# Placement of the node-sum evacuation and of the `u` matmuls within the software-pipelined edge loop of a GNN layer

A Trainium2 kernel in raw Bass, reviewed for correctness before it was run.

## The reference

~~~python
import numpy as np
import jax
import jax.numpy as jnp
def _softmax(x, axis=-1):
    return jax.nn.softmax(x, axis=axis)
def _gelu(x):
    return jax.nn.gelu(x, approximate=True)
def _silu(x):
    return jax.nn.silu(x)
def _sigmoid(x):
    return jax.nn.sigmoid(x)
def _layernorm(x, axis=-1, eps=1e-05):
    m = jnp.mean(x, axis=axis, keepdims=True)
    v = jnp.var(x, axis=axis, keepdims=True)
    return (x - m) / jnp.sqrt(v + eps)
def _scatter_add(tgt, idx, src, axis=0):
    return tgt.at[idx].add(src)
def _segment_sum(src, seg, n):
    return jax.ops.segment_sum(src, seg, n)
kernel_name = 'mk_gnn_preln_d1_gnn_r8_7c8c53'
def setup_inputs(seed: int=0):
    np.random.seed(seed)
    _w = jnp.asarray
    def _rec_inputs():
        import jax
        import jax.numpy as jnp
        _gk = jax.random.key(seed)
        x = -0.0005121 + 1.001 * jax.random.normal(jax.random.fold_in(_gk, 1), (6250, 64), jnp.float32)
        src = jax.random.randint(jax.random.fold_in(_gk, 2), (200000,), 0, 6250, jnp.int32)
        dst = jnp.minimum((6250 * jax.random.uniform(jax.random.fold_in(_gk, 3), (200000,)) ** 2.0).astype(jnp.int32), 49999)
        _o = jnp.argsort(dst, stable=True)
        src = src[_o]
        dst = dst[_o]
        edge_attr_64 = 0.000189758 + 1.00013 * jax.random.normal(jax.random.fold_in(_gk, 12), (200000, 64), jnp.float32)
        return (x, src, dst, edge_attr_64)
    x, src, dst, edge_attr_64 = _rec_inputs()
    def _L0_gnn_setup():
        import jax, jax.numpy as jnp
        import numpy as np
        N_NODES = 6250
        N_EDGES = 100000
        D_NODE = 64
        HID = 64
        N_TGT = 64
        def _init_linear(key, fan_in, fan_out):
            kw, kb = jax.random.split(key)
            bound = 1.0 / np.sqrt(fan_in)
            W = jax.random.uniform(kw, (fan_in, fan_out), minval=-bound, maxval=bound, dtype=jnp.float32)
            b = jax.random.uniform(kb, (fan_out,), minval=-bound, maxval=bound, dtype=jnp.float32)
            return (W, b)
        key = jax.random.key(seed)
        ks = jax.random.split(key, 8)
        x = jax.random.normal(ks[0], (N_NODES, D_NODE), dtype=jnp.float32)
        edge_index = jax.random.randint(ks[1], (2, N_EDGES), 0, N_NODES, dtype=jnp.int64)
        edge_attr = jax.random.normal(ks[2], (N_EDGES, HID), dtype=jnp.float32)
        u = jax.random.normal(ks[3], (1, 16), dtype=jnp.float32)
        batch = jnp.zeros((N_NODES,), dtype=jnp.int64)
        W1a, b1a = _init_linear(ks[4], D_NODE + HID, HID)
        W1b, b1b = _init_linear(ks[5], HID, HID)
        W2a, b2a = _init_linear(ks[6], D_NODE + HID, HID)
        W2b, b2b = _init_linear(ks[7], HID, N_TGT)
        return {'x': x, 'edge_index': edge_index, 'edge_attr': edge_attr, 'u': u, 'batch': batch, 'W1a': W1a, 'b1a': b1a, 'W1b': W1b, 'b1b': b1b, 'W2a': W2a, 'b2a': b2a, 'W2b': W2b, 'b2b': b2b}
    _L0_gnn_all = _L0_gnn_setup()
    _L0_gnn_in = {k: v for k, v in _L0_gnn_all.items() if k in ('u', 'W1a', 'b1a', 'W1b', 'b1b', 'W2a', 'b2a', 'W2b', 'b2b')}
    del _L0_gnn_all
    return {'x': x, 'src': src, 'dst': dst, 'edge_attr_64': edge_attr_64, 'L0_gnn_u': _L0_gnn_in['u'], 'L0_gnn_W1a': _L0_gnn_in['W1a'], 'L0_gnn_b1a': _L0_gnn_in['b1a'], 'L0_gnn_W1b': _L0_gnn_in['W1b'], 'L0_gnn_b1b': _L0_gnn_in['b1b'], 'L0_gnn_W2a': _L0_gnn_in['W2a'], 'L0_gnn_b2a': _L0_gnn_in['b2a'], 'L0_gnn_W2b': _L0_gnn_in['W2b'], 'L0_gnn_b2b': _L0_gnn_in['b2b']}
def reference(x, src, dst, edge_attr_64, L0_gnn_u, L0_gnn_W1a, L0_gnn_b1a, L0_gnn_W1b, L0_gnn_b1b, L0_gnn_W2a, L0_gnn_b2a, L0_gnn_W2b, L0_gnn_b2b):
    import jax
    import jax.numpy as jnp
    def _L0_gnn_ref(x, edge_index, edge_attr, u, batch, W1a, b1a, W1b, b1b, W2a, b2a, W2b, b2b):
        import jax, jax.numpy as jnp
        import numpy as np
        N_NODES = 6250
        N_EDGES = 100000
        D_NODE = 64
        HID = 64
        N_TGT = 64
        def _init_linear(key, fan_in, fan_out):
            kw, kb = jax.random.split(key)
            bound = 1.0 / np.sqrt(fan_in)
            W = jax.random.uniform(kw, (fan_in, fan_out), minval=-bound, maxval=bound, dtype=jnp.float32)
            b = jax.random.uniform(kb, (fan_out,), minval=-bound, maxval=bound, dtype=jnp.float32)
            return (W, b)
        row, col = (edge_index[0], edge_index[1])
        msg = jnp.concatenate([x[col], edge_attr], axis=1)
        msg = jnp.maximum(msg @ W1a + b1a, 0.0) @ W1b + b1b
        summed = jax.ops.segment_sum(msg, row, num_segments=x.shape[0])
        counts = jax.ops.segment_sum(jnp.ones((row.shape[0],), msg.dtype), row, num_segments=x.shape[0])
        agg = summed / jnp.maximum(counts, 1.0)[:, None]
        h = jnp.concatenate([x, agg], axis=1)
        out = jnp.maximum(h @ W2a + b2a, 0.0) @ W2b + b2b
        return out
    edge_index = jnp.stack([src, dst])
    batch0 = jnp.zeros((6250,), jnp.int32)
    h = jnp.maximum(_layernorm(x, axis=-1), 0.0)
    x = x + _L0_gnn_ref(h, edge_index, edge_attr_64, L0_gnn_u, batch0, L0_gnn_W1a, L0_gnn_b1a, L0_gnn_W1b, L0_gnn_b1b, L0_gnn_W2a, L0_gnn_b2a, L0_gnn_W2b, L0_gnn_b2b)
    return x
_drawn_inputs = setup_inputs
def setup_inputs(seed=0):
    import zlib
    import numpy as np
    out = dict(_drawn_inputs(seed))
    spreads = {}
    factors = {'edge_attr_64': 8.0,
     'L0_gnn_W1a': 6.748,
     'L0_gnn_b1a': 8.0,
     'L0_gnn_W1b': 2.915,
     'L0_gnn_b1b': 5.064,
     'L0_gnn_b2a': 5.473}
    for name, (base, spread) in spreads.items():
        noise = np.random.default_rng([zlib.crc32(name.encode()), seed]).standard_normal(out[name].shape)
        drawn = base * np.exp(spread * noise) if base else spread * noise
        out[name] = jnp.asarray(drawn.astype(out[name].dtype))
    for name, factor in factors.items():
        out[name] = (out[name] * factor).astype(out[name].dtype)
    return out
~~~

## The kernel before

This version deadlocked:

~~~text
DeadlockException: Deadlock detected!
simulate(): machine quiescent with 39 timeline(s) still parked — deadlock:
  core 0 I-10440: parked on DeviceAcquire { device: Engine { engine: PE, component: WAIT_STAGE }, role: OTHER, parts: DeviceParts { mask: 65535, mode: 0 } }
  core 0 I-10440: parked on SemWait { wait: SyncWait { sync_type: semaphore, id: 176, ant_name: Some("u_ready"), wait_mode: sem_ge_imm, wait_value: Some(9), wait_reg: None }, receive_overhead_ns: 29 }
  core 0 I-10441: parked on DeviceAcquire { device: Engine { engine: PE, component: WAIT_STAGE }, role: OTHER, parts: DeviceParts { mask: 65535, mode: 0 } }
  core 0 I-10443: parked on DeviceAcquire { device: Engine { engine: PE, component: WAIT_STAGE }, role: OTHER, parts: DeviceParts { mask: 65535, mode: 0 } }
  core 0 I-10445: parked on DeviceAcquire { device: Engine { engine: PE, component: WAIT_STAGE }, role: OTHER, parts: DeviceParts { mask: 65535, mode: 0 } }
  core 0 I-10448: parked on DeviceAcquire { device: Engine { engine: PE, component: WAIT_STAGE }, role: OTHER, parts: DeviceParts { mask: 65535, mode: 0 } }
  core 0 I-1898: parked on SemWait { wait: SyncWait { sync_type: semaphore, id: 193, ant_name: Some("sidx_ready"), wait_mode: sem_ge_imm, wait_value: Some(10), wait_reg: None }, receive_overhead_ns: 8 }
  core 0 I-396: parked on SemWait { wait: SyncWait { sync_type: semaphore, id: 184, ant_name: Some("z_d"), wait_mode: sem_ge_imm, wait_value: Some(15), wait_reg: None }, receive_overhead_ns: 0 }
[cut]
~~~

Parts that the change does not touch are left out, as marked.

~~~python
import concourse.bass as bass
from concourse import mybir
from contextlib import ExitStack
N_NODES, D, N_EDGES = 6250, 64, 200000
P = 128
TPG = 6
SUB = 3
SIDES = TPG // SUB
PAIRS_G = TPG // 2
NPG = 4
GE = P * TPG
GROUPS = -(-N_EDGES // GE)
ROWG = 4
ROWP = -(-(GROUPS + ROWG) // ROWG)
ALL = ROWP * ROWG
EDGES = ALL * GE
COLS = EDGES // P
BUCKETS = 10
UNITS = 5
PLACES = P // SIDES
BLOCKS = BUCKETS // SIDES
MACRO = 5
PER = BUCKETS // MACRO
NT = BUCKETS * UNITS
REAL = NT * P
NTURNS = -(-NT // NPG)
NTP = NTURNS * NPG
ROWS = REAL + P
TRASH = REAL
LOCAL = UNITS * P
W = D + 1
R = W + 1
BW = UNITS * W
PAD_NODE = N_NODES
TABLES = 3
LAG = 2
SR = 4
DR = 2
WIN = P // 3
START = 8
EPS = 1e-5
CONSTS = 14
POWER_STEP = 1 << 23
FIRST_POWER = (127 + 60) * POWER_STEP
SHIFT = 1.5 * 2.0 ** 23
FIRST = (1, 0, 1, 0, 0)
BODY = (1, 1, 1, 1, 0) * 2
LAST = (1, 0, 1, 0, 0)
MACROS = 29
TURNS = (MACROS - 1) // 2
DENSE = MACROS * MACRO
SPARSE = sum(FIRST) + TURNS * sum(BODY) + sum(LAST)
DG = DENSE + 1
DT = DG * TPG
FILLS = (((0, 0), (0, 1)), ((0, 2), (0, 3)), ((1, 0), (0, 4)), ((1, 1), (1, 2)), ((1, 3), (1, 4)))
CNT, DIG = D, W
MID = D + 4
LOW = MID + D
RW = LOW + D
PARTS = (0, MID, LOW)
# ... lines 61 to 68 left out
WCOLS = C_B2A + 1
PAIRS = NPG // 2
HALF = PAIRS * P
X_PARTS = [(0, 4), (4, NTURNS)]
P_PARTS = [(0, 6), (6, NTURNS - 2), (NTURNS - 2, NTURNS)]
CHUNKS = [(0, 1), (1, 3), (3, 6), (6, 9), (9, NTURNS)]
OUT_PARTS = [(0, 8), (8, NTURNS - 1), (NTURNS - 1, NTURNS)]
# ... lines 76 to 79 left out
def cols(m, n):
    return m * NPG, min(n * NPG, NT)
class Count:
    def __init__(self, base, per=0, turn=None):
        self.base, self.per, self.turn = base, per, turn
    def plus(self, k):
        return Count(self.base + k, self.per, self.turn)
    def times(self, k, more=0):
        return self.base * k + more if self.turn is None else self.turn * (self.per * k) + (self.base * k + more)
    def value(self, more=0):
        return self.times(1, more)
    def mod(self, n):
        assert self.per % n == 0
        return self.base % n
    def div(self, n):
        assert self.per % n == 0
        return Count(self.base // n, self.per // n, self.turn)
def cycles(eng, cycle):
    s = Count(0)
# ... lines 99 to 101 left out
    with eng.Fori(0, TURNS) as i:
        s = Count(s.base, sum(BODY), i)
        for q, n in enumerate(BODY):
            cycle(s, n, Count(MACRO + q, len(BODY), i), True, True)
            s = s.plus(n)
    s = Count(SPARSE - sum(LAST))
    for q, n in enumerate(LAST):
        cycle(s, n, Count(DENSE + q), False, True)
        s = s.plus(n)
def gnn_kernel(nc, x, e_t, src_col, dst_col, src_row, dst_row, weights, row_biases, out):
    f32, i32, i16, bf16 = mybir.dt.float32, mybir.dt.int32, mybir.dt.int16, mybir.dt.bfloat16
    ALU, ACT, AX = mybir.AluOpType, mybir.ActivationFunctionType, mybir.AxisListType
    assert DENSE + SPARSE == GROUPS and GROUPS + 2 <= ALL and DG * TPG <= COLS and 2 * D == P and N_NODES < REAL
    assert N_NODES % NT == 0 and max(*FIRST, *BODY, *LAST) == 1
    with ExitStack() as ctx:
        def sb(name, shape, dt=f32):
            return ctx.enter_context(nc.sbuf_tensor(name, shape, dt))
        def pb(name, shape, dt=f32):
            return ctx.enter_context(nc.psum_tensor(name, shape, dt))
        def sem(name):
            return ctx.enter_context(nc.semaphore(name))
        def sems(names):
            return [sem(name) for name in names.split()]
        p_table = nc.dram_tensor("p_table", [REAL, 3 * D], bf16).ap()
        ids = nc.dram_tensor("ids", [ALL, 2, GE], i16).ap()
        bases = nc.dram_tensor("bases", [1, ALL * SIDES], i32).ap()
        sums = [nc.dram_tensor(f"sums{k}", [ROWS, W], f32).ap() for k in range(TABLES)]
# ... lines 129 to 147 left out
        stat = sb("stat", [P, 3, NTP])
        ht = sb("ht", [P, NTURNS * HALF])
        stage = sb("stage", [P, max(5 * 2 * HALF, COLS + TPG * RW)])
        rank = sb("rank", [P, 2 * DT])
# ... lines 152 to 156 left out
        AREA = MACRO * BUCKETS * RW + BUCKETS * LOCAL // 2 + GE // 2
# ... lines 158 to 167 left out
        ROWW = ROWG * GE
# ... lines 169 to 218 left out
        S, DN = 0, 1
        RING = [SR, DR]
# ... lines 221 to 252 left out
        READS = (1, 3)
        def number(kind, g):
            return g.plus(0 if kind == DN else DENSE)
        def pipelined(eng, stages, straight=False):
            far = max(lead for lead, _ in stages)
            def step(b, t, peeled=False):
                for lead, stage in stages:
                    if not peeled or 0 <= t + lead < NTURNS:
                        stage((b + lead) % 2, t + lead)
            for t in range(-far, NTURNS if straight else 0):
                step(t % 2, t, peeled=True)
            if straight:
                return
            pairs = (NTURNS - far) // 2
            with eng.Fori(0, pairs) as i:
                for b in range(2):
                    step(b, i * 2 + b)
            for t in range(2 * pairs, NTURNS):
                step(t % 2, t, peeled=True)
        with nc.Block() as block:
            @block.sync
            def _(sp):
# ... lines 275 to 304 left out
                def load_windows(kind, g, bases_of):
                    slot = g.mod(RING[kind])
                    for side, base in enumerate(bases_of):
                        sp.dma_start(wp[kind][0:3 * WIN, slot, side, :], pieces[bass.ds(base, 3 * WIN), :]).then_inc(wp_in[kind][slot], 16)
                initial = [(k, Count(s)) for k in (S, DN) for s in range(RING[k])]
                for kind, g in initial:
# ... lines 311 to 343 left out
                refill(DN, Count(0))
                def cycle(s, n, t, routes, sums_too):
                    if not routes:
                        return
                    for k in range(n):
                        refill(S, s.plus(k + 1))
                    refill(DN, t.plus(1))
                cycles(sp, cycle)
                for kind, last in ((S, SPARSE - sum(LAST) + SR + 1), (DN, DENSE + DR + 1)):
                    for s in range(RING[kind]):
                        loads = len(range(s, last, RING[kind]))
                        for ring, each in ((et_in, 16), (wp_in, 16 * SIDES), (ids_in, 32 if kind == S else 16)):
                            sp.wait_ge(ring[kind][s], loads * each)
                sp.wait_ge(sums_done, 1)
                sp.wait_ge(summed, done(PER * DENSE))
                def load_sums(c, m, n):
                    a, b = (k * W for k in cols(m, n))
# ... lines 361 to 381 left out
            def _(pool):
                nc.gpsimd.memset(ident[:], 0.0).then_inc(consts_ready, 1)
                nc.gpsimd.iota(power_i[:], pattern=[[0, 1]], base=FIRST_POWER, channel_multiplier=-POWER_STEP).then_inc(consts_ready, 1)
                nc.gpsimd.iota(trash_i[:], pattern=[[0, 1]], base=TRASH, channel_multiplier=1).then_inc(consts_ready, 1)
                nc.gpsimd.iota(wlane_i[:], pattern=[[0, 1]], base=0, channel_multiplier=1).then_inc(consts_ready, 1)
                nc.gpsimd.iota(iota_i, pattern=[[1, LOCAL]], base=1, channel_multiplier=0).then_inc(consts_ready, 1)
                nc.gpsimd.memset(xs[:, NT:NTP, :], 0.0).then_inc(consts_ready, 1)
                pool.wait_ge(consts_ready, 6)
                nc.gpsimd.affine_select(out=ident[:], in_=ident[:], compare_op=ALU.not_equal, fill=1.0, base=0,
                                        pattern=[[-1, P]], channel_multiplier=1).then_inc(consts_ready, 1)
                nc.gpsimd.tensor_scalar(limit[:], power_i[:].bitcast(f32), 2.5, None, ALU.mult).then_inc(consts_ready, 1)
# ... lines 393 to 398 left out
                pool.wait_ge(ones_ready, 2)
                nc.gpsimd.affine_select(out=earlier, in_=ones[:], compare_op=ALU.is_ge, fill=0.0, base=-1,
                                        pattern=[[1, P]], channel_multiplier=-1).then_inc(consts_ready, 1)
                def zero(k):
# ... lines 403 to 429 left out
                def scatter(g):
# ... lines 431 to 433 left out
                    for k in range(TPG):
                        tile = Count(g.base * TPG + k, g.per * TPG, g.turn)
                        t, before = tile.mod(TABLES), tile.div(TABLES)
                        pool.wait_ge(scattered[t], before.times(16, 16))
# ... lines 438 to 450 left out
                with pool.If(fit == 1):
                    def cycle(s, n, t, routes, sums_too):
                        for k in range(n):
                            scatter(s.plus(k))
# ... lines 455 to 457 left out
                with pool.Else():
# ... lines 459 to 469 left out
                    def scatter_any(before, index, rows):
                        each = TPG // TABLES
                        for k in range(TPG):
# ... lines 473 to 475 left out
                            scatter_rows(k, t, index[:, k:k + 1], rows(k))
                    def cycle(s, n, t, routes, sums_too):
                        ended = Count(s.base + min(t.base, DENSE), s.per + t.per, t.turn)
                        for k in range(1, n + 1):
                            if s.per or s.base + k < SPARSE:
                                fetch(S, s.plus(k))
                        if routes:
# ... lines 483 to 506 left out
                nc.gpsimd.tensor_tensor(xs[:], xs[:], b2b, ALU.add).then_inc(xb_ready, 1)
                pool.wait_ge(summed, done(PER * DENSE))
                for k in range(TABLES):
                    nc.gpsimd.memset(tab[k][:, NT * W:NTP * W], 0.0).then_inc(xb_ready, 1)
                pool.wait_ge(xb_ready, 1 + TABLES)
                pool.sem_inc(pool_sum, START)
                with pool.Fori(0, NTURNS) as m:
                    part = bass.ds(m * (NPG * W), NPG * W)
                    pool.wait_ge(tables_in, done(m + 1))
                    nc.gpsimd.tensor_tensor(tab[1][:, part], tab[1][:, part], tab[2][:, part], ALU.add).then_inc(pool_sum, 1)
            @block.scalar
            def _(act):
# ... lines 519 to 555 left out
                def main(fit):
                    def split(kind, g, r):
                        if r == 0 and not fit:
                            act.wait_ge(zsum_ready[kind], done(g.times(3, 3)))
                        else:
# ... lines 561 to 569 left out
                    def keep_routed(t, f):
# ... lines 571 to 581 left out
                        if f == 0:
                            act.wait_ge(dense_ended, done(t.value()))
                        if not tiles:
                            act.wait_ge(routed_ready, done(t.times(len(FILLS), f)))
                            act.sem_inc(routed_ready, 1)
                            return
                        nc.scalar.activation(dsame[:, tiles[0]:tiles[-1] + 1, :], bank[:, 0:len(tiles), :], ACT.Copy).then_inc(routed_ready, 1)
                    def u_keep(i):
                        act.wait_ge(u_raw, done(i + 1))
                        nc.scalar.activation(ht[:, bass.ds(i * HALF, HALF)], l2_ps[i % 2][:, 0:HALF], ACT.Identity,
                                             bias=wts[:, C_B2A:C_B2A + 1]).then_inc(u_ready, 1)
                    def cycle(s, n, t, routes, sums_too):
                        if n:
                            keep_rows(s)
                        if n and (s.per or s.base + 1 < SPARSE):
                            split(S, s.plus(1), 0)
                        if routes:
                            for f in range(len(FILLS)):
                                keep_routed(t, f)
                            for r in range(3):
                                split(DN, t.plus(1), r)
                        if not sums_too:
                            for i in range(3 * t.base, min(3 * t.base + 3, NTURNS)):
                                u_keep(i)
                    split(S, Count(0), 0)
# ... lines 607 to 629 left out
            def _(dve):
# ... lines 631 to 650 left out
                by_group = row_i[0].rearrange("p (r c) -> p r c", r=ROWG * SIDES)
                step(nc.vector.tensor_reduce(glow[:, 0, :], by_group, AX.X, ALU.min))
                nc.vector.tensor_scalar(glow_i[:], glow[:, 0, :], float(REAL - WIN), 3.0, ALU.min, ALU.mult).then_inc(bases_ready, 1)
                def of(m, k):
                    return stat[:, k, bass.ds(m * NPG, NPG)]
# ... lines 656 to 731 left out
                nc.vector.scalar_tensor_tensor(out=digits[:, :, :, 0], in0=by_tile(bucket), scalar=-float(UNITS), in1=by_tile(column),
                                               op0=ALU.mult, op1=ALU.add)
                step(nc.vector.tensor_scalar(digits[:, :, :, 1], by_tile(lane), 1.0, None, ALU.add))
                dve.wait_ge(flag_ready, 1)
                dve.wait_ge(src_ready, 2)
                def hot(kind, g):
                    slot = g.mod(RING[kind])
                    dve.wait_ge(ids_in[kind][slot], g.div(SR).times(32, 32) if kind == S else g.div(DR).times(16, 16))
                    dst = ids_s[:, slot, 1, :] if kind == S else ids_d[:, slot, :]
                    for k in range(SIDES):
                        half = slice(k * SUB * P, (k + 1) * SUB * P)
                        ins = nc.vector.tensor_scalar(hots[kind][:, g.mod(2), half], dst[:, half],
                                                      basew[:, bass.ds(number(kind, g).times(SIDES, k), 1)], None, ALU.is_equal)
                    ins.then_inc(hot_ready[kind], 1)
                def same_src(g):
                    dve.wait_ge(comb_ready, done(g.value(-1)))
                    for k in range(TPG):
                        ins = nc.vector.tensor_scalar(same[:, g.mod(2), k, :], ids_s[:, g.mod(SR), 0, k * P:(k + 1) * P],
                                                      srcf[:, bass.ds(number(S, g).times(TPG, k), 1)], None, ALU.is_equal)
                    ins.then_inc(same_ready, 1)
                def split_rows(g):
                    dve.wait_ge(split_ready[S], done(g.value(1)))
                    for r in range(2):
                        at = PARTS[r]
                        if r:
                            dve.wait_ge(parts_ready, done(g.times(2, 1)))
                        nc.vector.tensor_tensor(r3[S][:, :, PARTS[r + 1]:PARTS[r + 1] + D], r3[S][:, :, at:at + D],
                                                halves(S)[:, :, at:at + D], ALU.subtract).then_inc(parts_ready, 1)
                def pick_first(g):
                    b, slot = g.mod(2), g.mod(SR)
                    dve.wait_ge(rows_ready, done(g.value(1)))
                    nc.vector.scalar_tensor_tensor(out=pick[:, b, :], in0=vv[:, slot, :, W], scalar=limit[:, 0:1],
                                                   in1=src_t[:, bass.ds(number(S, g).times(TPG), TPG)], op0=ALU.is_lt,
                                                   op1=ALU.mult).then_inc(pick_ready, 1)
                    dve.wait_ge(pick_ready, done(g.value(1)))
                    dve.wait_ge(groups_ended, done(g.value(1 - SR)))
                    nc.vector.tensor_scalar(sidx[:, slot, :], pick[:, b, :], trash[:, 0:1], None, ALU.add).then_inc(sidx_ready, 1)
                def slots(t):
                    dve.wait_ge(routing, done(t.times(len(FILLS))))
                    nc.vector.tensor_copy(r3[DN][:, :, DIG:DIG + 2],
                                          digits.rearrange("p k g c -> p k (g c)")[:, :, bass.ds(t.times(2), 2)])
                    for k in range(TPG):
                        ins = nc.vector.tensor_scalar(oh1[:, k, :], iota[:], pos[:, bass.ds(t.value(k * DG), 1)], None, ALU.is_equal)
                    ins.then_inc(slots_ready, 1)
                def locals_of(n):
                    macro, k = n.div(MACRO), n.mod(MACRO)
                    dve.wait_ge(routed_ready, done(macro.times(len(FILLS) * MACRO, len(FILLS) * MACRO)))
                    rows = routed[:, macro.mod(2), PER * k:PER * (k + 1), :, :]
                    nc.vector.scalar_tensor_tensor(out=local[:, n.mod(2), :].rearrange("p (b g) -> p b g", b=PER), in0=rows[:, :, :, DIG],
                                                   scalar=float(P), in1=rows[:, :, :, DIG + 1],
                                                   op0=ALU.mult, op1=ALU.add).then_inc(local_ready, 1)
                def nodes(n, h):
                    dve.wait_ge(local_ready, done(n.value(1)))
                    for g in range(h * MACRO, (h + 1) * MACRO):
                        nc.vector.tensor_scalar(oh2[:, g, :], iota[:], local[:, n.mod(2), g:g + 1], None,
                                                ALU.is_equal).then_inc(nodes_ready, 1)
                def add_sums(n, h):
                    first = (PER * n.mod(MACRO) + h) * BW
                    dve.wait_ge(summing, done(n.times(BUCKETS, MACRO * (h + 1))))
                    part = dense[:, first:first + BW]
                    nc.vector.tensor_tensor(part, l2_ps[h][:, 0:BW], part, ALU.add).then_inc(summed, 1)
                def fast():
                    def cycle(s, n, t, routes, sums_too):
                        now = t.plus(-MACRO)
                        if sums_too:
                            if now.per or now.base > 0:
                                add_sums(now.plus(-1), 1)
                            nodes(now, 1)
                        if n:
                            pick_first(s)
                        if n and (s.per or s.base + 2 < SPARSE):
                            hot(S, s.plus(2))
                            same_src(s.plus(2))
                        if n and (s.per or s.base + 1 < SPARSE):
                            split_rows(s.plus(1))
                        if sums_too:
                            add_sums(now, 0)
                        if routes:
                            slots(t.plus(1))
                            hot(DN, t.plus(2))
                        if now.per or -1 <= now.base < DENSE - 1:
                            locals_of(now.plus(1))
                            nodes(now.plus(1), 0)
                    for k in range(TABLES):
                        dve.wait_ge(scattered[k], 16)
                    for kind in (S, DN):
                        hot(kind, Count(0))
                    same_src(Count(0))
                    slots(Count(0))
                    for kind in (S, DN):
                        hot(kind, Count(1))
                    same_src(Count(1))
                    split_rows(Count(0))
                    cycles(dve, cycle)
                    add_sums(Count(DENSE - 1), 1)
                def general():
                    def index(kind, g):
                        slot = 2 if kind == DN else g.mod(2)
                        nc.vector.tensor_scalar(gidx[:, slot, :], dsti[:, bass.ds(number(kind, g).times(TPG), TPG)], 1.0, None,
                                                ALU.mult).then_inc(gidx_ready[kind], 1)
                    def add(kind, g):
                        slot = 2 if kind == DN else g.mod(2)
                        z = z_ps[kind][:, 0:TPG * D].rearrange("p (t d) -> p t d", d=D)
                        dve.wait_ge(z_ready[kind], done(g.times(READS[kind], 1)))
                        dve.wait_ge(gathered[slot], g.times(16 * TPG, 16 * TPG) if kind == DN else g.div(2).times(16 * TPG, 16 * TPG))
                        for c in range(3):
                            if c:
                                dve.wait_ge(zsum_ready[kind], done(g.times(3, c)))
                            nc.vector.tensor_tensor(z, z, grow[:, slot, :, c, :], ALU.add).then_inc(zsum_ready[kind], 1)
                    def same_slots(t):
                        dve.wait_ge(routing, done(t.times(len(FILLS))))
                        dve.wait_ge(dsrc_in, t.times(16, 16))
                        for k in range(TPG):
                            ins = nc.vector.tensor_scalar(oh1[:, k, k % SUB * P:(k % SUB + 1) * P], dsrc[:, k * P:(k + 1) * P],
                                                          srcf[:, bass.ds(t.times(TPG, k), 1)], None, ALU.is_equal)
                        ins.then_inc(slots_ready, 1)
                    def dense_rows(t):
                        dve.wait_ge(routed_ready, done(t.times(len(FILLS), len(FILLS))))
                        for r in (1, 2):
                            nc.vector.tensor_tensor(dsame[:, :, 0:D], dsame[:, :, 0:D], dsame[:, :, PARTS[r]:PARTS[r] + D],
                                                    ALU.add).then_inc(dsum_ready, 1)
                            dve.wait_ge(dsum_ready, done(t.times(2, r)))
                        nc.vector.scalar_tensor_tensor(out=dpick[:], in0=dsame[:, :, W], scalar=limit[:, 0:1],
                                                       in1=src_t[:, bass.ds(t.times(TPG), TPG)], op0=ALU.is_lt,
                                                       op1=ALU.mult).then_inc(dpick_ready, 1)
                        dve.wait_ge(dpick_ready, done(t.value(1)))
                        nc.vector.tensor_scalar(dsidx[:], dpick[:], trash[:, 0:1], None, ALU.add).then_inc(dsidx_ready, 1)
                    def cycle(s, n, t, routes, sums_too):
                        following = n and (s.per or s.base + 1 < SPARSE)
                        if following:
                            index(S, s.plus(1))
                        if routes:
                            index(DN, t.plus(1))
                        if sums_too:
                            dve.sem_inc(nodes_ready, BUCKETS)
                        if following:
                            add(S, s.plus(1))
                        if n:
                            pick_first(s)
                        if n and (s.per or s.base + 2 < SPARSE):
                            hot(S, s.plus(2))
                            same_src(s.plus(2))
                        if following:
                            split_rows(s.plus(1))
                        if routes:
                            hot(DN, t.plus(2))
                            dense_rows(t)
                            add(DN, t.plus(1))
                            same_slots(t.plus(1))
                        if sums_too:
                            dve.wait_ge(summing, done(t.times(BUCKETS, BUCKETS - MACRO * BUCKETS)))
                            dve.sem_inc(summed, PER)
                    dve.wait_ge(ids_out, 32)
                    step(nc.vector.memset(basew[:], -1.0))
                    step(nc.vector.memset(oh1[:], 0.0))
                    step(nc.vector.memset(words(0, n_routed + n_oh2), 0.0))
                    step(nc.vector.tensor_copy(r3[DN][:, :, W:R], power))
                    dve.wait_ge(dst_in, 16)
                    for kind in (S, DN):
                        index(kind, Count(0))
# ... lines 892 to 938 left out
                def result(b, m):
                    dve.wait_ge(res_raw, done(m + 1))
                    nc.vector.tensor_tensor(xc[:, bass.ds(m * NPG, NPG), :],
                                            c_ps[b][:, 0:NPG * D].rearrange("p (t d) -> p t d", d=D),
                                            xs[:, bass.ds(m * NPG, NPG), :], ALU.add).then_inc(res_ready, 1)
                dve.wait_ge(u_ready, done(NTURNS))
                dve.wait_ge(summed, done(PER * DENSE))
                dve.wait_ge(xb_ready, 1 + TABLES)
                pipelined(dve, [(3, add_dense), (3, add_tables), (1, ustar), (3, counts),
                                (3, inverse), (1, hidden_sum), (3, mean_of), (0, result)])
            @block.tensor
            def _(pe):
# ... lines 951 to 974 left out
                nc.tensor.matmul(c_ps[0][:, P:P + 1], wts[:, C_W2A_BOT:C_W2A_BOT + P], wts[:, C_B1B:C_B1B + 1],
                                 start=True, stop=True).then_inc(wc_raw, 1)
                pe.wait_ge(ht_kept, done(NTURNS))
                pe.wait_ge(ident_b_ready, 1)
                pe.wait_ge(masks_ready, BUCKETS)
# ... lines 980 to 996 left out
                pe.wait_ge(ident_b_ready, 3)
                pe.wait_ge(p_ready, done(NTURNS))
                def z(kind, g):
                    slot = g.mod(RING[kind])
# ... lines 1001 to 1009 left out
                    t.then_inc(z_ready[kind], 1)
                def take_off(kind, g, r):
                    pe.wait_ge(split_ready[kind], done(g.times(3, r + 1)))
                    nc.tensor.matmul(z_ps[kind][:, 0:TPG * D], minus_b[:], halves(kind)[:, :, PARTS[r]:PARTS[r] + D],
                                     start=False, stop=True, skip_group_check=True).then_inc(z_ready[kind], 1)
                def combine(g):
                    b = g.mod(2)
                    pe.wait_ge(same_ready, done(g.value(1)))
                    pe.wait_ge(parts_ready, done(g.times(2, 2)))
                    pe.wait_ge(rows_ready, done(g.value(-1)))
                    for k in range(TPG):
                        for r in range(3):
                            n = D if r else R
                            t = nc.tensor.matmul(c_ps[b][:, k * R:k * R + n], same[:, b, k, :], halves(S)[:, k, PARTS[r]:PARTS[r] + n],
                                                 start=r == 0, stop=r == 2)
                    t.then_inc(comb_ready, 1)
                def route(t, f):
                    if f == 0:
                        pe.wait_ge(slots_ready, done(t.value(1)))
                        pe.wait_ge(split_ready[DN], done(t.times(3, 3)))
                    pe.wait_ge(routed_ready, done(t.times(len(FILLS), max(0, f - 1))))
                    for i, (side, block) in enumerate(FILLS[f]):
                        for k in range(side * SUB, (side + 1) * SUB):
                            ins = nc.tensor.matmul(l1_ps[f % 2][:, i * RW:(i + 1) * RW], oh1[:, k, block * P:(block + 1) * P],
                                                   halves(DN)[:, k, :], start=k == side * SUB, stop=k == (side + 1) * SUB - 1)
                    ins.then_inc(routing, 1)
                def sum_nodes(n, g):
                    h = g // MACRO
                    rows = routed[:, n.div(MACRO).mod(2), PER * n.mod(MACRO) + h, g % MACRO, :]
                    pe.wait_ge(nodes_ready, done(n.times(BUCKETS, g + 1)))
                    if g % MACRO == 0:
                        pe.wait_ge(summed, done(n.times(PER, h - 1)))
                    for u in range(UNITS):
                        for r in range(3):
                            w = D if r else W
                            ins = nc.tensor.matmul(l2_ps[h][:, u * W:u * W + w], oh2[:, g, u * P:(u + 1) * P],
                                                   rows[:, PARTS[r]:PARTS[r] + w], start=g % MACRO == 0 and u == 0 and r == 0, stop=True,
                                                   skip_group_check=True)
                    ins.then_inc(summing, 1)
                def u(i):
                    pe.wait_ge(u_ready, done(i - 1))
                    for j in range(PAIRS):
                        ins = nc.tensor.matmul(l2_ps[i % 2][:, j * P:(j + 1) * P], wts[:, C_W2A_TOP:C_W2A_TOP + P],
                                               ht[:, i * HALF + j * P:i * HALF + (j + 1) * P], start=True, stop=True)
                    ins.then_inc(u_raw, 1)
                for kind in (S, DN):
                    z(kind, Count(0))
                for r in range(2):
                    take_off(DN, Count(0), r)
                def cycle(s, n, t, routes, sums_too):
                    now = t.plus(-MACRO)
                    def sums_of(*chunks):
                        if sums_too:
                            for g in chunks:
                                sum_nodes(now, g)
                    if n:
                        combine(s)
                    if n and (s.per > 0 or s.base + 1 < SPARSE):
                        z(S, s.plus(1))
                    for f, chunks in enumerate(((0,), (1,), (2, 3), (4,), ())):
                        if routes:
                            route(t, f)
                        sums_of(*chunks)
                    if routes:
                        z(DN, t.plus(1))
                    if not sums_too:
                        for i in range(3 * t.base, min(3 * t.base + 3, NTURNS)):
                            u(i)
                    sums_of(5, 6)
                    if routes:
                        take_off(DN, t.plus(1), 0)
                    sums_of(7, 8)
                    if routes:
                        take_off(DN, t.plus(1), 1)
                    sums_of(9)
                    if t.per == 0 and t.base == MACRO - 1:
                        pe.wait_ge(u_ready, done(NTURNS))
                cycles(pe, cycle)
                pe.wait_ge(rows_ready, done(SPARSE))
                pe.wait_ge(summed, done(PER * DENSE))
                pe.wait_ge(routed_ready, done(len(FILLS) * DENSE))
                pe.wait_ge(split_ready[DN], done(3 * DG))
                def mean_t(b, m):
                    pe.wait_ge(a_ready, done(m + 1))
                    pe.wait_ge(at_ready, done(m - 1))
                    pe.sem_inc(pe_past, 1)
                    for j in range(PAIRS):
                        t = nc.tensor.transpose(t_ps[b][:, j * P:(j + 1) * P], pair(a_st, b, j), ident[:])
                    t.then_inc(at_raw, 1)
                def hidden(b, m):
                    pe.wait_ge(at_ready, done(m + 1))
                    pe.wait_ge(hsum_ready, done(m - 1))
                    nc.tensor.matmul(z_ps[b][:, 0:HALF], wcq[:, 0:P], at_st[:, b, :], start=True, stop=True).then_inc(hid_raw, 1)
                def met_t(b, m):
                    pe.wait_ge(met_ready, done(m + 1))
                    pe.wait_ge(ustar_ready, done(m - 1))
                    for j in range(PAIRS):
                        t = nc.tensor.matmul(met_ps[b][:, j * P:(j + 1) * P], pair(met, b, j), ident_b[:], start=True, stop=True)
                    t.then_inc(met_raw, 1)
                def out_rows(b, m):
                    pe.wait_ge(hid_ready, done(m + 1))
                    pe.wait_ge(res_ready, done(m - 1))
                    for j in range(PAIRS):
                        t = nc.tensor.matmul(c_ps[b][:, j * P:(j + 1) * P], hid_st[:, b, j * P:(j + 1) * P],
                                             wts[:, C_W2B:C_W2B + P], start=True, stop=True)
                    t.then_inc(res_raw, 1)
                pipelined(pe, [(1, hidden), (2, mean_t), (0, out_rows), (2, met_t)])
def kernel(x, src, dst, edge_attr_64, L0_gnn_u, L0_gnn_W1a, L0_gnn_b1a, L0_gnn_W1b, L0_gnn_b1b, L0_gnn_W2a, L0_gnn_b2a,
           L0_gnn_W2b, L0_gnn_b2b):
    import numpy as np
    import concourse.bacc as bacc
    from concourse.bass_utils import run_bass_kernel_spmd
    more = EDGES - N_EDGES
    e = np.pad(np.asarray(edge_attr_64), ((0, more), (0, 0)))
    e_t = e.reshape(EDGES // (2 * P), 2, P, D).transpose(1, 3, 0, 2).reshape(2 * D, EDGES // 2)
    src_p = np.pad(np.asarray(src), (0, more), constant_values=PAD_NODE)
    dst_p = np.pad(np.asarray(dst), (0, more), mode="edge")
    w1a, w1b, w2a, w2b = (np.asarray(w) for w in (L0_gnn_W1a, L0_gnn_W1b, L0_gnn_W2a, L0_gnn_W2b))
    b1a, b1b, b2a, b2b = (np.asarray(b) for b in (L0_gnn_b1a, L0_gnn_b1b, L0_gnn_b2a, L0_gnn_b2b))
    def twice(w):
        return np.block([[w, np.zeros_like(w)], [np.zeros_like(w), w]])
    parts = [twice(w1a[D:]), twice(w1a[:D]), twice(w1b.T), twice(w2a[:D]), twice(w2a[D:]), twice(w2b),
             np.tile(b1b, 2)[:, None], np.tile(b2a, 2)[:, None]]
    arrays = {
        "x": np.pad(np.asarray(x), ((0, REAL - N_NODES), (0, 0))),
        "e_t": e_t,
        "src_col": src_p.reshape(COLS, P).T, "dst_col": dst_p.reshape(COLS, P).T,
        "src_row": src_p.reshape(ROWP, ROWG * GE), "dst_row": dst_p.reshape(ROWP, ROWG * GE),
        "weights": np.concatenate(parts, axis=1),
        "row_biases": np.concatenate([b1a, b2b])[None],
    }
    arrays = {"in_" + n: np.ascontiguousarray(a) for n, a in arrays.items()}
    nc = bacc.Bacc("TRN2", target_bir_lowering=False, num_devices=1)
    args = [nc.dram_tensor(n, a.shape, mybir.dt.from_np(a.dtype), kind="ExternalInput").ap() for n, a in arrays.items()]
    out = nc.dram_tensor("out_0", (N_NODES, D), mybir.dt.float32, kind="ExternalOutput").ap()
    gnn_kernel(nc, *args, out)
    r = run_bass_kernel_spmd(nc, [arrays], core_ids=[0])
    return r.results[0]["out_0"]
~~~

## The change

The edge loop runs dense and sparse groups together, with node sums trailing the routing by one macro of five cycles. The five opening cycles have no node sums, so the tensor engine uses them and the idle `l2_ps` banks to compute `u`, the node half of the second MLP's first layer, three turns per cycle. This version places those matmuls at the end of the cycle, behind both `take_off` steps. It also makes each cycle evacuate both of its own node-sum halves, so the vector engine needs no carried step between cycles and no epilogue.

~~~diff
--- before.py
+++ after.py
@@ -793,10 +793,8 @@
                 def fast():
                     def cycle(s, n, t, routes, sums_too):
                         now = t.plus(-MACRO)
                         if sums_too:
-                            if now.per or now.base > 0:
-                                add_sums(now.plus(-1), 1)
                             nodes(now, 1)
                         if n:
                             pick_first(s)
                         if n and (s.per or s.base + 2 < SPARSE):
@@ -811,8 +809,10 @@
                             hot(DN, t.plus(2))
                         if now.per or -1 <= now.base < DENSE - 1:
                             locals_of(now.plus(1))
                             nodes(now.plus(1), 0)
+                        if sums_too:
+                            add_sums(now, 1)
                     for k in range(TABLES):
                         dve.wait_ge(scattered[k], 16)
                     for kind in (S, DN):
                         hot(kind, Count(0))
@@ -822,9 +822,8 @@
                         hot(kind, Count(1))
                     same_src(Count(1))
                     split_rows(Count(0))
                     cycles(dve, cycle)
-                    add_sums(Count(DENSE - 1), 1)
                 def general():
                     def index(kind, g):
                         slot = 2 if kind == DN else g.mod(2)
                         nc.vector.tensor_scalar(gidx[:, slot, :], dsti[:, bass.ds(number(kind, g).times(TPG), TPG)], 1.0, None,
@@ -1071,18 +1070,18 @@
                             route(t, f)
                         sums_of(*chunks)
                     if routes:
                         z(DN, t.plus(1))
-                    if not sums_too:
-                        for i in range(3 * t.base, min(3 * t.base + 3, NTURNS)):
-                            u(i)
                     sums_of(5, 6)
                     if routes:
                         take_off(DN, t.plus(1), 0)
                     sums_of(7, 8)
                     if routes:
                         take_off(DN, t.plus(1), 1)
                     sums_of(9)
+                    if not sums_too:
+                        for i in range(3 * t.base, min(3 * t.base + 3, NTURNS)):
+                            u(i)
                     if t.per == 0 and t.base == MACRO - 1:
                         pe.wait_ge(u_ready, done(NTURNS))
                 cycles(pe, cycle)
                 pe.wait_ge(rows_ready, done(SPARSE))
~~~

## The check

The check is the build for the chip, then a run in the instruction-level simulator with its race detector on. The run must end, and the outputs must be finite and agree with the reference within bounds. The ways it can end:

A. it passes
B. a data race: two accesses to the same memory (SBUF, PSUM or DRAM) that nothing orders, a PSUM bank conflict among them
C. a semaphore race: a wait that different increments can meet, or an increment or clear that is not ordered with a wait and can change what the wait sees
D. deadlock or hang: instructions wait on each other for ever, whether the build finds the cycle, the simulator stops, or the run times out
E. NaN or inf turns up in an output or on the way
F. wrong values: finite, but they differ from the reference by more than the check allows
G. a read of memory that was never written or still holds another tile's data, or an access out of bounds
H. the build refuses the kernel: no space, an operand or instruction that the hardware rules do not allow, or a check of the builder such as low-precision accumulation
I. the chip stops the program with an error

## The review, before the run

**The old stall.** The parked wait `u_ready >= 9` fits `done(k) = START + k`, so PE stood in `u(2)` of cycle 0, waiting for `u_keep(0)`. ACT reaches `u_keep` only after `split(DN, t.plus(1), r)` for r = 0..2. Splits 1 and 2 need `take_off(DN, t+1, 0)` and `take_off(DN, t+1, 1)`, which PE had queued behind `u`.

PE now issues z(DN), both `take_off`s, then `u`. The `take_off`s need only splits 0 and 1, and ACT can finish split 2 after the second one. ACT then runs `u_keep(0)`, which needs only `u(0)`, and `u(2)` is released. That cycle is gone.

**`u` counts.** NTURNS = 13. Cycles 0..4 issue turns 0–2, 3–5, 6–8, 9–11 and 12 on both PE and ACT, from the same range expression. `u(i)` waits for `u_keep(i-2)`, the last reader of `l2_ps[i % 2]`. At t = 4 ACT reaches `u_keep(12)` after splits whose `take_off`s PE has already issued. `pe.wait_ge(u_ready, done(NTURNS))` therefore returns, and it orders every `u_keep` read before `sum_nodes(0, 0)` reuses the banks.

**`ht` in place.** `u_keep(i)` overwrites the columns `u(i)` read, after `u_raw`. Earlier PE readers precede it in PE order, and `ht_kept` covers the writes. DVE waits for `u_ready` before the tail.

**`add_sums` order on DVE.** The old call opened the next cycle and the new one closes the current cycle, so the steady-state DVE sequence is unchanged. The difference is at the boundaries.
- In the old loop body `now.per` is 10, so the guard was true on trip 0 with `now` = 0. It emitted `add_sums(-1, 1)`, which would add a stale bank and one extra `summed`.
- Now each n in 0..144 gives exactly two increments, 290 = PER*DENSE. That matches the waits on PE, SP, Pool and DVE.

**`l2_ps` reuse by node sums.** `sum_nodes(n, 0)` waits for 2n-1 `summed`, the index of `add_sums(n-1, 0)`. `sum_nodes(n, 5)` waits for 2n, which includes `add_sums(n-1, 1)`. DVE issues both before PE can need them.

**`oh2` reuse.** `nodes(now, 1)` rewrites chunks 5..9 after `add_sums(now-1, 1)` waited for all ten sums. `nodes(now+1, 0)` rewrites 0..4 after `add_sums(now, 0)` waited for five. Safe.

**Does the closing wait block PE?** `add_sums(now, 1)` needs `sums_of(9)`.
- `sums_of(9)` sits behind z(DN, t+1), whose `hot` was issued a cycle earlier.
- It also sits behind two `take_off`s, which depend on ACT.
- `nodes(now, 1)` is already issued at the top of the DVE cycle.
- In the shown code nothing PE does in cycle t needs a later DVE instruction.
- `slots(t+1)` and `hot(DN, t+2)` precede the wait.

**Written-bits.** The Trainium skill's PSUM page says a starting matmul clears bits, not data, over the bank. The two `u` matmuls per bank are complete in themselves, so the second leaves the first's data readable. `sum_nodes` starts once per half; later unit columns find clear bits and overwrite, then accumulate parts 1 and 2. PE reopens a bank only after the semaphore from its reader, so no bank collision follows.

**`dense` accumulation.** The same slice recurs every five n. The PE wait on `summed` followed by DVE's wait on `summing` orders the two adds.

**Loop indices.** 5 + 14*10 = 145 routed cycles and five closing ones; the sparse groups total 2 + 112 + 2 = 116. The `mod` and `div` periods divide evenly.

**Least trust.** The old run stopped in cycle 0, so it proves nothing about the later loop and tail. The elided fast-path waits in `keep_routed`, and the tail's reuse of aliased memory, are the weakest places. The visible tail stages have consistent leads and counts.

Chances: A 73%, B 7%, C 3%, D 7%, E 1%, F 5%, G 2%, H 1%, I 1%.

Forecast: A

## The result

The version passed the check.

## Why

**The old stall.** PE's order in an opening cycle was `z(DN, t.plus(1))`, then `u(i)` for up to three turns, then `take_off(DN, t.plus(1), 0)` and `take_off(DN, t.plus(1), 1)`. ACT's order is `split(DN, t.plus(1), r)` for r = 0, 1, 2, then `u_keep(i)`.

PE was parked on `u_ready` at 9. If `done(k)` is `START` + k (its definition is left out), that is `pe.wait_ge(u_ready, done(i - 1))` with i = 2, the third turn of cycle 0. Turns 0 and 1 pass at once. Turn 2 needs `u_keep(0)`, which stands behind split 2. Split 2 needs the second `take_off`, which stood behind `u(2)` on PE. ACT's parked wait is not in the printed part of the log, and `split`'s wait line is left out, so ACT's half of the loop is read from `READS = (1, 3)` and the order of calls.

**Why the new order ends.** Both `take_off` calls now precede `u`. They wait on `split_ready[kind]` for splits 0 and 1 only, which ACT reaches without any `u_keep` of the same cycle; those of earlier cycles need only `u` turns that PE has already issued. A near miss would be to put `u` between the two `take_off` calls: split 2 would still lack its input and the same loop would close (not run).

**Handover of `l2_ps`.** For n = 0, `sum_nodes` waits on `summed` at `done(-1)` and `done(0)`, which hold nothing back. What separates the last `u_keep` reads from the first `sum_nodes` writes is `pe.wait_ge(u_ready, done(NTURNS))` at t = 4. The ranges give turns 0–2, 3–5, 6–8, 9–11 and 12, so 13 increments arrive. Without that line nothing in the shown code orders `u_keep(12)` and `sum_nodes(0, 0)`, which use the same bank, `l2_ps[0]` (not run).

**Count of `summed`.** Each n from 0 to 144 gives one `add_sums(n, 0)` and one `add_sums(n, 1)`, hence 290 = `PER * DENSE`. `sum_nodes` for half h waits for 2n + h - 1. For h = 1 that is 2n, which includes `add_sums(n - 1, 1)`, the last reader of that bank.

The old code broke this. In the first cycle of the loop body `now` has base 0 and per 10, so `if now.per or now.base > 0` held on the first trip and emitted `add_sums` for n = -1. Its wait is `done(-10 + 10)`, already met. It would have added whatever `l2_ps[1]` held into the slice for `mod` 4, and put every later `summed` count one ahead. The old run stopped earlier, so this effect was not run.

**The closing wait on DVE.** `add_sums(now, 1)` needs all ten sums. For these PE needs `nodes(now, 0)`, issued one cycle earlier, and `nodes(now, 1)`, at the top of this cycle. It also needs `slots(t)` and `hot(DN, t+1)` from the previous cycle.

Before it, `locals_of(now.plus(1))` waits on `routed_ready`. When t is 4 modulo 5, that includes the fills of group t itself. PE's `route(t, f)` needs `slots(t)`, ACT's splits of group t from the cycle before, and ACT's earlier fills. The sums between the fills are chunks 0 to 4, so in the shown code neither depends on a later DVE instruction.

**Reuse of `oh2`.** `nodes(now+1, 0)` follows `add_sums(now, 0)`, which waited for five sums. The next `nodes(now, 1)` follows the closing `add_sums`, which waited for ten.

**Not settled.** The pass shows the run ended without a reported race and with values in bounds. It does not show which of `fast` and `general` ran, nor that the waits in the left-out lines suffice for other inputs.

## On a chip

No chip run is shown, so timing and speed on hardware stay open. By the Trainium skill's PSUM page, trn2 keeps data and written-bits across kernels in a process and raises no error when accumulation flags are wrong. The shown `u` and `sum_nodes` groups open with a starting matmul, so by the code they do not depend on inherited bits.

## The review in hindsight

The review was right. The deciding step was laying the PE and ACT orders side by side, tying the parked value 9 to `u(2)`, and seeing that, of the next group's splits, the new order needs only 0 and 1 before `u`. It also counted `summed` to 290 and found that the old guard would have emitted an add for n = -1 that the deadlock had hidden.

One gap was real. In arguing that the closing `add_sums` does not block PE, it named `slots` and `hot` but did not work out the wait in `locals_of`, which stands just before it. When t is 4 modulo 5, that wait covers fills of the same cycle. It holds, because in the shown code `route(t, f)` and chunks 0 to 4 need no later DVE work, but that needed saying.

The claim about split 2 rested on a wait line that is left out. The review stated it as a fact where the call order only implies it.

## What to carry to other kernels

When work is inserted into an in-order engine stream and throttled by a semaphore from another engine, write both orders side by side and ask what the other engine must pass before it gives the increment. Anything it needs from the first engine must come before the wait for that increment. When a pipelined step moves between cycles, recount its increments on the first trip of the runtime loop, since a guard that Python evaluates once while building the loop body cannot exclude that trip alone.
